# A change to a kernel

A Trainium2 kernel in raw Bass. Each change is traced through the code before it is run; then its result is given, and at the end why.

## The inputs

From the reference program:

~~~python
kernel_name = 'mk_adj_preln_d4_adj_r2_6878c0'
~~~

The reference program's inputs, by name, type and shape:

~~~text
x: float32 [128, 128, 128]
adj: float32 [128, 128, 128]
nodemask: float32 [128, 128]
L0_gnn_weight: float32 [256, 128]
L0_gnn_bias: float32 [128]
L1_gnn_weight: float32 [5, 128, 128]
L1_gnn_w_ih: float32 [384, 128]
L1_gnn_w_hh: float32 [384, 128]
L1_gnn_b_ih: float32 [384]
L1_gnn_b_hh: float32 [384]
L2_gnn_gamma: float32 [128]
L2_gnn_beta: float32 [128]
L2_gnn_W_self: float32 [128, 128]
L2_gnn_W_neigh: float32 [128, 128]
L3_gnn_eps: float32 [1]
L3_gnn_W1: float32 [128, 256]
L3_gnn_b1: float32 [256]
L3_gnn_W2: float32 [256, 128]
L3_gnn_b2: float32 [128]
~~~

## The kernel

This version passes the check below. Parts that the changes do not touch are left out, as marked.

~~~python
from contextlib import ExitStack
import concourse.bass as bass
from concourse import mybir
from concourse.alu_op_type import AluOpType as ALU
F32 = mybir.dt.float32
F16 = mybir.dt.float16
I32 = mybir.dt.int32
ACT = mybir.ActivationFunctionType
AX = mybir.AxisListType.X
P = 128
GRAPHS = 128
GB = 4
RING = 4
NG = GRAPHS // GB
W = GB * P
# ... lines 16 to 28 left out
NQ = NG // SLOTS
def after(eng, sem, value):
    if not (isinstance(value, int) and value <= 0):
        eng.wait_ge(sem, value)
def staggered(eng, stages, then=(), shift=0):
    def plain(part, t):
        for lag, stage in part:
            if 0 <= t - lag < NG:
                stage((t - lag) // RING, (t - lag) % RING)
    def head_of(part):
        head = max(lag for lag, _ in part) + RING
        return head + -head % RING
    def looped(part):
        head = head_of(part)
        with eng.Fori(0, (NG - head) // RING) as i:
            for u in range(RING):
                for lag, stage in part:
                    k = head + u - lag
                    stage(i + k // RING, k % RING)
    for t in range(head_of(stages)):
        plain(stages, t)
    looped(stages)
    if then:
        for t in range(NG, NG + shift + head_of(then)):
            plain(stages, t)
            plain(then, t - NG - shift)
        looped(then)
        stages = then
    for t in range(NG, NG + head_of(stages) - RING):
        plain(stages, t)
def at_ticks(tasks):
    def stage(q, b):
        if isinstance(q, int) and RING * q + b in tasks:
            tasks[RING * q + b]()
    return 0, stage
def dma_count(q, b, back):
    return (b - back) % RING, 16 * (q + (b - back) // RING + 1)
def cols(tile, g, j=None):
    return tile[:, bass.ds(g * W, W)] if j is None else tile[:, bass.ds(g * W + j * P, P)]
def graphs(ap):
    return ap.rearrange("p (b d) -> p b d", b=GB)
def statistics(nc, dve, x_of, stats, stats_done, mv, moments_done, var, var_ready, nth):
    def raw():
        for j in range(GB):
            last = nc.vector.bn_stats(stats[:, j, :], x_of(j))
        last.then_inc(stats_done, 1)
    def moments():
        dve.wait_ge(stats_done, nth)
        nc.vector.nop(nofuse=True)
        for j in range(GB):
            last = nc.vector.bn_aggr(mv[:, j, :], stats[:, j, :])
        last.then_inc(moments_done, 1)
    def variance():
        dve.wait_ge(moments_done, nth)
        nc.vector.tensor_scalar(var, mv[:, :, 1], LN_EPS, None, ALU.add).then_inc(var_ready, 1)
    return raw, moments, variance
def per_node(ap):
    return ap.to_broadcast([P, GB, P])
def layer0(nc, c):
    x, adjT, pattern, sums = c["x"], c["adjT"], c["pattern"], c["sums"]
    with ExitStack() as ctx:
        sb = lambda name, shape, dt=F32: ctx.enter_context(nc.sbuf_tensor(name, shape, dt))
        sem = lambda name: ctx.enter_context(nc.semaphore(name))
        ring = lambda name, n, shape, dt=F32: [sb(f"l0_{name}{b}", shape, dt) for b in range(n)]
        ps = lambda name, shape: ctx.enter_context(nc.psum_tensor(name, shape, F32))
        wcat = sb("l0_wcat", [P, 2, P])
        bias = sb("l0_bias", [P, 1, P])
        adj = ring("adj", RING, [P, GB, P])
        hn = ring("hn", RING, [P, GB, P])
        hT = ring("hT", 2, [P, GB, P])
        aT = ring("aT", 2, [P, GB, P])
        u = ring("u", 2, [P, GB, P + 1])
        pre = ring("pre", 2, [P, GB, P])
        stats = ring("stats", 2, [P, GB, 6])
        mv = ring("mv", 2, [P, GB, 2])
        var = ring("var", 2, [P, GB])
        rstd = ring("rstd", RING, [P, GB])
        rinv = ring("rinv", 2, [P, GB])
        psA, psH = ps("l0_psA", [P, GB, P]), ps("l0_psH", [P, GB, P])
        ps1 = ps("l0_ps1", [P, GB, 2 * P])
# ... lines 109 to 115 stand in the diff
        msg_from = scratch_from + flat_weights
        msgT = adjT[:, msg_from:msg_from + LAYERS * P].rearrange("p (l k) -> p l k", l=LAYERS)
        ihT = adjT[:, msg_from + LAYERS * P:msg_from + (LAYERS + GATES) * P]
        fold = [ps2[0][:, 0], ps2[0][:, 1], ps2[1][:, 0], ps2[1][:, 1],
                ps1[:].rearrange("p (t j) d -> p t (j d)", t=2)[:, 0]]
        ext = sb("ext", [P, 2])
        ext_all = sb("ext_all", [P, 2])
        top = sb("top", [P, 4])
        wscale = sb("wscale", [P, 1])
        bih = sb("bih", [P, GATES])
        bhh = sb("bhh", [P, GATES])
        fold_loaded = sem("fold_loaded")
        gates_loaded, ident0, ident_ok, folded, copied, extremes, spread, link, split_done = (
            sem(n) for n in "gates_loaded ident0 ident_ok folded copied extremes spread link split_done".split())
        w_loaded = sem("l0_w_loaded")
        x_loaded = [sem(f"x_loaded{b}") for b in range(RING)]
# ... lines 132 to 146 stand in the diff
                for dst, src in ((wide[:, LAYERS, :], c["hhT_in"]), (bih[:], c["bih_in"]),
                                 (bhh[:], c["bhh_in"]), (c["mask"][:], c["mask_in"])):
                    sp.dma_start(dst, src).then_inc(gates_loaded, 16)
                sp.dma_start(wcat[:], c["l0_w_in"].rearrange("(t k) o -> k t o", t=2)).then_inc(w_loaded, 16)
                sp.dma_start(bias[:, 0], c["l0_b_in"]).then_inc(w_loaded, 16)
            def scratch_free():
                sp.wait_ge(split_done, 1)
            def load(q, b):
                g = RING * q + b
                after(sp, stats_done, g - 3)
# ... lines 157 to 163 stand in the diff
                  .then_inc(adj_loaded[b], 16)
            def keep(q, b):
                g = RING * q + b
                sp.wait_ge(aT_done, g + 1)
                nc.sync.nop(nofuse=True)
                sp.dma_start(graphs(cols(adjT, g)), aT[b % 2][:]).then_inc(kept[b], 16)
            staggered(sp, [(5, keep), (0, load), at_ticks({1: load_weights, RING + 7: scratch_free})])
            for b in range(RING):
                sp.wait_ge(kept[b], 16 * NG // RING)
        @block.gpsimd
        def _(pool):
            def centre(q, b):
                g = RING * q + b
                pool.wait_ge(var_ready, g + 1)
                nc.gpsimd.tensor_tensor(rstd[b][:], var[b % 2][:], c["minus_half"][:], ALU.pow)\
                  .then_inc(rstd_ready, 1)
                after(pool, rows_turned, g - 3)
                nc.gpsimd.tensor_tensor(hn[b][:], graphs(cols(x, g)), per_node(mv[b % 2][:, :, 0:1]),
                                        ALU.subtract).then_inc(centred, 1)
            def add_bias(q, b):
                g = RING * q + b
                pool.wait_ge(own_done, g + 1)
                nc.gpsimd.tensor_tensor(pre[b % 2][:], pre[b % 2][:], bias[:].to_broadcast([P, GB, P]),
                                        ALU.add).then_inc(biased, 1)
            def reduce_extremes():
                pool.wait_ge(extremes, 2)
                nc.gpsimd.partition_all_reduce(ext_all[:], ext[:], P,
                                               bass.bass_isa.ReduceOp.absmax).then_inc(spread, 1)
            nc.gpsimd.memset(c["ident"][:], 0.0).then_inc(ident0, 1)
            pool.wait_ge(ident0, 1)
            nc.gpsimd.affine_select(out=c["ident"][:], in_=c["ident"][:], compare_op=ALU.not_equal, fill=1.0,
                                    base=0, pattern=[[-1, P]], channel_multiplier=1).then_inc(ident_ok, 1)
            pool.wait_ge(ones_set, 4)
            staggered(pool, [(6, add_bias), (1, centre), at_ticks({8: reduce_extremes})])
        @block.vector
        def _(dve):
            def of(q, b):
                g = RING * q + b
                return statistics(nc, dve, lambda j: cols(x, g, j), stats[b % 2], stats_done, mv[b % 2],
                                  moments_done, var[b % 2][:], var_ready, g + 1)
            def raw(q, b):
                g = RING * q + b
                dve.wait_ge(x_loaded[b], dma_count(q, b, 0)[1])
                after(dve, centred, g - 1)
                of(q, b)[0]()
            def binary(q, b):
                g = RING * q + b
# ... lines 211 to 225 stand in the diff
                g = RING * q + b
                dve.wait_ge(sums_done, g + 1)
                nc.vector.tensor_scalar(rinv[b % 2][:], sums[:, bass.ds(g * 2 * GB, GB)], ROW_EPS, None, ALU.add)\
                  .then_inc(row_done, 1)
            def inverse(q, b):
                dve.wait_ge(row_done, RING * q + b + 1)
                nc.vector.reciprocal(rinv[b % 2][:], rinv[b % 2][:]).then_inc(rinv_done, 1)
            def gather(q, b):
                g = RING * q + b
                dve.wait_ge(biased, g + 1)
                dve.wait_ge(rinv_done, g + 1)
                for j in range(GB):
                    last = nc.vector.scalar_tensor_tensor(pre[b % 2][:, j, :], of_graph(b, j)[:, 0:P],
                                                          rinv[b % 2][:, j:j + 1], pre[b % 2][:, j, :],
                                                          ALU.mult, ALU.add)
                last.then_inc(gathered, 1)
            def close(q, b):
                g = RING * q + b
                dve.wait_ge(gathered, g + 1)
                nc.vector.scalar_tensor_tensor(cols(x, g), pre[b % 2][:].rearrange("p b d -> p (b d)"), 0.0,
                                               cols(x, g), ALU.max, ALU.add).then_inc(x_done, 1)
            flat = wide.rearrange("p l e -> p (l e)")
            w_hi, w_lo = (c[n][:].rearrange("p l e -> p (l e)") for n in ("w_hi", "w_lo"))
            count = [0]
            def linked(ins):
                count[0] += 1
                ins.then_inc(link, 1)
                dve.wait_ge(link, count[0])
            def copy_folded():
                for l in range(LAYERS):
                    dve.wait_ge(folded, l + 1)
                    nc.vector.tensor_copy(wide[:, l, :], fold[l][:, 0:GATES * P]).then_inc(copied, 1)
            def extreme(side, op):
                def task():
                    dve.wait_ge(copied, LAYERS)
                    dve.wait_ge(gates_loaded, 4 * 16)
                    nc.vector.tensor_reduce(ext[:, side:side + 1], flat, AX, op).then_inc(extremes, 1)
                return task
            def scales():
                dve.wait_ge(spread, 1)
                linked(nc.vector.tensor_tensor(top[:, 1:2], ext_all[:, 0:1], ext_all[:, 1:2], ALU.max))
                linked(nc.vector.tensor_scalar(top[:, 2:3].bitcast(I32), top[:, 1:2].bitcast(I32), 0x7F800000,
                                               None, ALU.bitwise_and))
                linked(nc.vector.tensor_scalar(top[:, 0:1], top[:, 2:3], 2.0 ** -60, None, ALU.max))
                linked(nc.vector.reciprocal(top[:, 3:4], top[:, 0:1]))
                linked(nc.vector.tensor_scalar(wscale[:], top[:, 3:4], SW, None, ALU.mult))
                nc.vector.tensor_scalar(c["gscale"][:], top[:, 0:1], 1.0 / (SW * SH), None, ALU.mult)
                nc.vector.tensor_scalar(c["bhn"][:], bhh[:, 2:3], wscale[:], SH, ALU.mult, ALU.mult)
                nc.vector.tensor_tensor(c["brz"][:], bih[:, 0:2], bhh[:, 0:2], ALU.add)
                nc.vector.tensor_copy(c["bin"][:], bih[:, 2:3])
            def split_high():
                linked(nc.vector.tensor_scalar(w_hi, flat, wscale[:], None, ALU.mult))
            def split_low():
                nc.vector.scalar_tensor_tensor(w_lo, flat, wscale[:], w_hi, ALU.mult, ALU.subtract)\
                  .then_inc(split_done, 1)
            nc.vector.memset(c["minus_half"][:], -0.5).then_inc(ones_set, 1)
            nc.vector.memset(c["ones"][:], 1.0).then_inc(ones_set, 1)
            for b in range(2):
                nc.vector.memset(u[b][:, :, P:P + 1], 1.0).then_inc(ones_set, 1)
# ... lines 285 to 291 stand in the diff
        def _(act):
            def scale(q, b):
                g = RING * q + b
                act.wait_ge(centred, g + 1)
                act.wait_ge(rstd_ready, g + 1)
                for j in range(GB):
                    last = nc.scalar.activation(hn[b][:, j, :], hn[b][:, j, :], ACT.Copy,
                                                scale=rstd[b][:, j:j + 1])
                last.then_inc(rows_ready, 1)
            def turned(q, b):
                g = RING * q + b
                act.wait_ge(rows_turned, g + 1)
                after(act, first_done, g - 1)
                nc.scalar.activation(hT[b % 2][:], psH[:], ACT.Relu).then_inc(hT_done, 1)
                act.wait_ge(adj_turned, g + 1)
# ... lines 307 to 313 stand in the diff
                after(act, second_done, g - 1)
                nc.scalar.activation(u[b % 2][:, :, 0:P], ps1[:, :, P:2 * P], ACT.Copy).then_inc(u_done, 1)
                after(act, x_done, g - 1)
                nc.scalar.activation(pre[b % 2][:], ps1[:, :, 0:P], ACT.Copy).then_inc(own_done, 1)
            for dst, src in ((msgT, c["msgT_in"].rearrange("l k c -> k l c")), (ihT, c["ihT_in"])):
                act.dma_start(dst, src).then_inc(fold_loaded, 16)
            staggered(act, [(4, turned), (5, products), (2, scale)])
            act.wait_ge(own_done, NG)
        @block.tensor
        def _(pe):
            def turn(q, b):
                g = RING * q + b
                pe.wait_ge(adj_loaded[b], dma_count(q, b, 0)[1])
                after(pe, aT_done, g)
                for j in range(GB):
                    last = nc.tensor.transpose(psA[:, j, :], adj[b][:, j, :], c["ident"][:])
                last.then_inc(adj_turned, 1)
                pe.wait_ge(rows_ready, g + 1)
                after(pe, hT_done, g)
# ... lines 333 to 345 stand in the diff
                after(pe, own_done, g)
                for j in range(GB):
                    last = nc.tensor.matmul(ps1[:, j, :], hT[b % 2][:, j, :],
                                            wcat[:].rearrange("k t o -> k (t o)"), start=True, stop=True)
                last.then_inc(first_done, 1)
            def second(q, b):
# ... lines 352 to 358 stand in the diff
                last.then_inc(second_done, 1)
            pe.wait_ge(fold_loaded, 2 * 16)
            for l in range(LAYERS):
                nc.tensor.matmul(fold[l][:, 0:GATES * P], msgT[:, l, :], ihT, start=True, stop=True)\
                  .then_inc(folded, 1)
            pe.wait_ge(w_loaded, 32)
# ... lines 365 to 371 stand in the diff
    with ExitStack() as ctx:
        sb = lambda name, shape, dt=F32: ctx.enter_context(nc.sbuf_tensor(name, shape, dt))
        sem = lambda name: ctx.enter_context(nc.semaphore(name))
        ps = lambda name: ctx.enter_context(nc.psum_tensor(name, [P, W], F32))
        state = [sb(f"state{j}", [P, W]) for j in range(SLOTS)]
        state_hi = [sb(f"state_hi{j}", [P, W], F16) for j in range(SLOTS)]
        state_lo = [sb(f"state_lo{j}", [P, W], F16) for j in range(SLOTS)]
        node_hi = [sb(f"node_hi{b}", [P, W], F16) for b in range(2)]
        node_lo = [sb(f"node_lo{b}", [P, W], F16) for b in range(2)]
        agg_hi = [sb(f"agg_hi{b}", [P, W], F16) for b in range(2)]
        agg_lo = [sb(f"agg_lo{b}", [P, W], F16) for b in range(2)]
        cand = [sb(f"cand{b}", [P, W]) for b in range(2)]
        zgate = [sb(f"zgate{b}", [P, W]) for b in range(2)]
        diff = sb("diff", [P, W])
        rows = sb("rows", [P, W])
        stats = sb("l1_stats", [P, GB, 6])
        left_words = pattern[:].bitcast(F32)
        left_stats = lambda group, j: left_words[:, bass.ds(group * (W // 2) + 6 * j, 6)]
        mv = sb("l1_mv", [P, SLOTS, GB, 2])
        var = sb("l1_var", [P, SLOTS, GB])
        rstd = sb("l1_rstd", [P, SLOTS, GB])
        psT = [ps(f"psT{b}") for b in range(2)]
        psQ = [ps(f"psQ{b}") for b in range(2)]
        psR, psZ, psI, psH = ps("psR"), ps("psZ"), ps("psI"), ps("psHn")
        (r_ready, z_ready, i_ready, h_ready, r_done, z_done, reset_done, pre_done, n_done, diff_done,
         gated, state_new) = (sem(n) for n in (
             "r_ready z_ready i_ready h_ready r_done z_done reset_done pre_done n_done diff_done "
             "gated state_new").split())
        (turned, node_hi_done, node_ready, agg_ready, agg_hi_done, agg_split, state_hi_done,
         state_ready) = (sem(n) for n in (
             "turned node_hi_done node_ready agg_ready agg_hi_done agg_split state_hi_done state_ready").split())
        (stats_done, moments_done, var_ready, rstd_ready, centred, rows_ready, out_turned, out_done) = (
            sem("l1_" + n) for n in (
                "stats_done moments_done var_ready rstd_ready centred rows_ready out_turned out_done").split())
        left_stats_done, x_stats_kept = sem("left_stats_done"), sem("x_stats_kept")
        no_sum_done, sums_safe, roots_done = sem("no_sum_done"), sem("sums_safe"), sem("roots_done")
        block = ctx.enter_context(nc.Block())
        def place(q, k):
            nth = k * STAGGER % SLOTS
            since = k - STAGGER * nth
            group = SLOTS * (q + since // QUAD) + nth
            busy = not isinstance(group, int) or 0 <= group < NG
            return busy, since % QUAD < SLOTS, group, since % QUAD // SLOTS
        def steps_before(q, k):
            if isinstance(q, int):
                return sum(place(0, p)[0] for p in range(QUAD * q + k))
            return q * QUAD + (k - EMPTY)
        def quads(eng, step):
            for k in range(QUAD):
                step(0, k)
            with eng.Fori(1, NQ - 1) as q:
                for k in range(QUAD):
                    step(q, k)
            for k in range(QUAD + STAGGER * (SLOTS - 1) - 1):
                step(NQ - 1, k)
        def enters(q, k, by):
            busy, new, group, _ = place(q, k + by)
            return busy and new, group
        def last_start(q, k):
            past = next(p for p in range(1, QUAD) if place(q, k - p)[1])
            return past, place(q, k - past)[2]
        def statistics_at(q, k, later):
            nth, odd = divmod(k - later - STATS_FROM, 2)
            if odd or not 0 <= nth < SLOTS or (isinstance(q, int) and q >= NQ - 1):
                return None
            return SLOTS * (q + 1) + nth, nth
        @block.tensor
        def _(pe):
            def gate(bank, gate_at, layer, hi, lo, start, stop):
                w_at = bass.ts(gate_at, P)
                nc.tensor.matmul(bank[:], w_hi[:, layer, w_at], hi, start=start, stop=False)
                nc.tensor.matmul(bank[:], w_hi[:, layer, w_at], lo, start=False, stop=False)
                return nc.tensor.matmul(bank[:], w_lo[:, layer, w_at], hi, start=False, stop=stop)
            def turn(bank, src):
                for j in range(GB):
                    last = nc.tensor.transpose(bank[:, bass.ts(j, P)], src[:, bass.ts(j, P)], c["ident"][:])
                return last
            def transposes(q, k):
                busy, new, group, _ = place(q, k)
                b = k % 2
                if new:
                    left = group - SLOTS
                    if not (isinstance(left, int) and left < 0):
# ... lines 455 to 457 left out
                        turn(psT[b], state[k % SLOTS]).then_inc(out_turned, 1)
                    if busy:
                        pe.wait_ge(rows_ready, group + 1)
                        after(pe, node_ready, steps_before(q, k))
                        turn(psT[1 - b], rows).then_inc(turned, 1)
                elif busy:
# ... lines 464 to 466 left out
                    if past == 1 or isinstance(q, int):
                        pe.wait_ge(state_hi_done, steps_before(q, k - past + 1))
                    if past == 2 or isinstance(q, int):
                        after(pe, out_done, started - SLOTS + 1)
                    turn(psT[b], state[k % SLOTS]).then_inc(turned, 1)
            def aggregate(q, k):
# ... lines 473 to 478 left out
                for j in range(GB):
                    at = bass.ts(j, P)
# ... lines 481 to 511 left out
        def _(act):
            def node_high(q, k):
# ... lines 514 to 522 left out
                nc.scalar.activation(node_hi[b][:], rows[:] if new else psT[b][:], ACT.Copy, scale=SH)\
                  .then_inc(node_hi_done, 1)
            def first_state(q, k):
                if enters(q, k, 0)[0]:
                    slot, b = k % SLOTS, k % 2
                    act.wait_ge(turned, steps_before(q, k + 1))
                    nc.scalar.activation(state[slot][:], psT[1 - b][:], ACT.Copy)
                    nc.scalar.activation(state_hi[slot][:], psT[1 - b][:], ACT.Copy, scale=SH)\
                      .then_inc(state_hi_done, 1)
            def aggregate_hi(q, k):
                if place(q, k)[0]:
# ... lines 534 to 536 left out
                    nc.scalar.activation(agg_hi[b][:], psQ[b][:], ACT.Copy).then_inc(agg_hi_done, 1)
            def step(q, k):
# ... lines 539 to 555 left out
                if busy3 and not new3:
                    act.wait_ge(state_new, before)
                    slot = (k - 1) % SLOTS
                    nc.scalar.activation(state_hi[slot][:], state[slot][:], ACT.Copy, scale=SH)\
# ... lines 560 to 570 left out
        def _(pool):
# ... lines 572 to 576 left out
            def centre(q, k, group):
                nth = k * STAGGER % SLOTS
                if not (isinstance(group, int) and group == 0):
# ... lines 580 to 585 left out
            def root_of_sums(q, part):
                at = sums[:, bass.ds(q * 2 * GB * SLOTS + part * GB, GB)]
# ... lines 588 to 616 left out
        def _(dve):
            def of(group, nth):
                return statistics(nc, dve, lambda j: cols(x, group, j), stats, stats_done, mv[:, nth],
                                  moments_done, var[:, nth, :], var_ready, group + 1)
            def raw(group, nth):
                after(dve, moments_done, group)
                of(group, nth)[0]()
            def moments(group, nth):
                after(dve, centred, group - SLOTS + 1)
                _, moments_, variance_ = of(group, nth)
# ... lines 627 to 629 left out
            def make_rows(group, nth):
                dve.wait_ge(centred, group + 1)
                dve.wait_ge(rstd_ready, group + 1)
                for j in range(GB):
                    last = nc.vector.tensor_scalar(rows[:, bass.ts(j, P)], rows[:, bass.ts(j, P)],
# ... lines 635 to 654 left out
            def leave(group, b):
                dve.wait_ge(out_turned, group + 1)
                for j in range(GB):
                    last = nc.vector.scalar_tensor_tensor(
                        cols(x, group, j), psT[b][:, bass.ts(j, P)],
                        c["mask"][:, bass.ds(group * GB + j, 1)], cols(x, group, j), ALU.mult, ALU.add)
# ... lines 661 to 671 left out
            def step(q, k):
# ... lines 673 to 693 left out
                if new2 and not (isinstance(group2, int) and group2 < SLOTS):
# ... lines 695 to 699 left out
                if not (isinstance(q, int) and q == 0):
# ... lines 701 to 706 left out
            nc.vector.tensor_scalar(no_sum[:], sums[:], 0.0, None, ALU.is_equal).then_inc(no_sum_done, 1)
# ... lines 708 to 710 left out
            nc.vector.tensor_tensor(sums[:], sums[:], no_sum[:], ALU.add).then_inc(sums_safe, 1)
# ... lines 712 to 720 left out
            left_raw(NG - 1)
            dve.wait_ge(left_stats_done, NG)
            dve.wait_ge(z_ready, NG * LAYERS)
            nc.vector.tensor_copy(c["x_stats"].rearrange("p (g m) -> p g m", m=6 * GB),
                                  left_words.rearrange("p (g w) -> p g w", g=NG)[:, :, 0:6 * GB])\
              .then_inc(x_stats_kept, 1)
            dve.wait_ge(x_stats_kept, 1)
def layers_2_and_3(nc, c):
    HID = 2
    SHIFT = 2
    x, adjT, sums = c["x"], c["adjT"], c["sums"]
    with ExitStack() as ctx:
# ... lines 733 to 735 left out
        ps = lambda name, shape: ctx.enter_context(nc.psum_tensor(name, shape, F32))
        wcat = sb("l2_wcat", [P, 2, P])
        gb = sb("l2_gb", [P, 2])
        has_sum = sb("l2_has_sum", [P, NG * 2 * GB])
        rows = ring("rows", RING, [P, GB, P])
        xn = ring("xn", RING, [P, GB, P])
        aS_u = sb("aS_u", [P, 2, 2, W])
# ... lines 743 to 757 left out
        ps2 = [ps(f"l2_ps2{b}", [P, GB, P]) for b in range(2)]
        (w_loaded, w_link, w_ready, fetched, moments_done, inner_ready, rows_ready,
         stats2_done, moments2_done, var2_ready, rstd2_ready, centred, xn_ready, aS_ready, xn_turned, xnT_done,
         first_done, u_done, own_done, second_done, pre_done, abs_done, exp_done, log_done, soft_done,
         x_done) = (
            sem("l2_" + n) for n in (
                "w_loaded w_link w_ready fetched moments_done inner_ready rows_ready "
                "stats2_done moments2_done var2_ready rstd2_ready centred xn_ready aS_ready xn_turned xnT_done "
                "first_done u_done own_done second_done pre_done abs_done exp_done log_done soft_done "
# ... lines 767 to 787 left out
        psG, psO = [flat(tile) for tile in psX], ps2
        psA = [tile[:].rearrange("p (t j) d -> p t (j d)", t=HID) for tile in ps1]
        block = ctx.enter_context(nc.Block())
        @block.sync
        def _(sp):
            sp.dma_start(wcat[:, 0, :], c["l2_ws_in"]).then_inc(w_loaded, 16)
            sp.dma_start(wcat[:, 1, :], c["l2_wn_in"]).then_inc(w_loaded, 16)
            sp.dma_start(gb[:], c["l2_gb_in"]).then_inc(w_loaded, 16)
            for dst, src in ((w1[:], c["l3_w1_in"].rearrange("k (t o) -> k t o", t=HID)),
# ... lines 797 to 799 left out
                sp.dma_start(dst, src).then_inc(w3_loaded, 16)
            def store(q, b):
                g = RING * q + b
                sp.wait_ge(out_ready, g + 1)
                sp.dma_start(c["out"][bass.ts(g, GB)].rearrange("b n d -> n b d"), out[b][:])\
                  .then_inc(stored[b], 16)
            staggered(sp, [(0, store)])
            for b in range(RING):
                sp.wait_ge(stored[b], 16 * NG // RING)
        @block.gpsimd
        def _(pool):
# ... lines 811 to 821 left out
            def scale_adj(q, b):
                g = RING * q + b
                if isinstance(q, int) and q == 0:
                    pool.wait_ge(w_ready, 1)
                after(pool, second_done, g - 1)
                s_in = sums[:, bass.ds(g * 2 * GB, GB)].rearrange("p (j o) -> p j o", o=1)
# ... lines 828 to 839 left out
            def loops(q, b):
                g = RING * q + b
                if isinstance(q, int) and q == 0:
                    pool.wait_ge(loop_ready, GB)
                    pool.wait_ge(centred, NG)
                    pool.wait_ge(stats2_done, NG)
# ... lines 846 to 852 left out
            staggered(pool, [(10, add), (2, centre), (2, root2), (5, scale_adj)],
                      [(7, add_b2), (0, root3), (1, loops)], SHIFT)
        @block.vector
        def _(dve):
            def fetch(q, b):
                g = RING * q + b
                after(dve, moments_done, g - 1)
                nc.vector.tensor_copy(stats[b % 2][:], c["x_stats"][:, bass.ds(g * 6 * GB, 6 * GB)])\
                  .then_inc(fetched, 1)
            def moments(q, b):
# ... lines 863 to 867 left out
                for j in range(GB):
                    last = nc.vector.bn_aggr(mv[b % 2][:, j, :], stats[b % 2][:, bass.ts(j, 6)])
# ... lines 870 to 901 left out
            def outer(q, b):
                g = RING * q + b
                dve.wait_ge(second_done, g + 1)
                dve.wait_ge(own_done, g + 1)
                for j in range(GB):
                    last = nc.vector.scalar_tensor_tensor(pre[b][:, j, :], ps2[b % 2][:, j, :],
                                                          sums[:, bass.ds(g * 2 * GB + GB + j, 1)],
# ... lines 909 to 935 left out
            def finish3(q, b):
                g = RING * q + b
                dve.wait_ge(projected, g + 1)
                if isinstance(q, int) and q == 0:
                    dve.wait_ge(pre_done, NG)
                before, count = dma_count(q, b, RING)
                after(dve, stored[before], count)
# ... lines 943 to 951 left out
            def factors():
# ... lines 953 to 956 left out
                nc.vector.tensor_tensor(sums[:], sums[:], has_sum[:], ALU.mult).then_inc(w_link, 1)
                dve.wait_ge(w_link, 2)
                outer_part = sums[:].rearrange("p (g t j) -> p g t j", t=2, j=GB)[:, :, 1, :]
                nc.vector.tensor_scalar(outer_part, outer_part, -1.0, None, ALU.mult).then_inc(w_ready, 1)
                dve.wait_ge(w_ready, 1)
            staggered(dve, [(9, finish), (1, clip), (0, fetch), (7, outer), (1, raw2), (0, moments),
# ... lines 963 to 966 left out
        def _(act):
            def scale(q, b):
# ... lines 969 to 971 left out
                for j in range(GB):
                    last = nc.scalar.activation(xn[b][:, j, :], xn[b][:, j, :], ACT.Copy,
                                                scale=rstd2[b][:, j:j + 1])
                last.then_inc(xn_ready, 1)
            def turned(q, b):
                g = RING * q + b
                act.wait_ge(xn_turned, g + 1)
                after(act, first_done, g - 1)
                nc.scalar.activation(xnT[b % 2][:], psX[b % 2][:], ACT.Identity, bias=gb[:, 1:2],
                                     scale=gb[:, 0:1]).then_inc(xnT_done, 1)
            def products(q, b):
                g = RING * q + b
                act.wait_ge(first_done, g + 1)
                after(act, second_done, g - 1)
                nc.scalar.activation(u[b % 2][:], ps1[b % 2][:, :, P:2 * P], ACT.Copy).then_inc(u_done, 1)
                after(act, pre_done, g - 3)
                nc.scalar.activation(own[b][:], ps1[b % 2][:, :, 0:P], ACT.Copy).then_inc(own_done, 1)
# ... lines 989 to 999 left out
            def mixed_rows(q, b):
                g = RING * q + b
                act.wait_ge(mixed, g + 1)
                if isinstance(q, int) and q == 0:
                    act.wait_ge(first_done, NG)
                after(act, hidden, g - 1)
                nc.scalar.activation(gT[b % 2][:], psG[b % 2][:], ACT.Copy).then_inc(gT_done, 1)
            def hidden_rows(q, b):
                g = RING * q + b
                act.wait_ge(hidden, g + 1)
                if isinstance(q, int) and q == 0:
                    act.wait_ge(second_done, NG)
                after(act, projected, g - 1)
                for t in range(HID):
                    last = nc.scalar.activation(hid[b % 2][:, t, :], psA[b % 2][:, t, :], ACT.Relu,
# ... lines 1015 to 1019 left out
            staggered(act, [(4, turned), (8, magnitude), (3, scale), (8, exponential), (5, products),
# ... lines 1021 to 1023 left out
        def _(pe):
            def turn(q, b):
# ... lines 1026 to 1031 left out
            def first(q, b):
                g = RING * q + b
                pe.wait_ge(xnT_done, g + 1)
                after(pe, own_done, g - 1)
# ... lines 1036 to 1038 left out
                last.then_inc(first_done, 1)
            def second(q, b):
                g = RING * q + b
                pe.wait_ge(u_done, g + 1)
                pe.wait_ge(aS_ready, g + 1)
                after(pe, pre_done, g - 1)
                for j in range(GB):
                    last = nc.tensor.matmul(ps2[b % 2][:, j, :], aS[b % 2][:, j, :], u[b % 2][:, j, :],
                                            start=True, stop=True)
                last.then_inc(second_done, 1)
            def mix(q, b):
# ... lines 1050 to 1052 left out
                if isinstance(q, int) and q == 0:
                    pe.wait_ge(xnT_done, NG)
                after(pe, gT_done, g - 1)
                for j in range(GB):
                    last = nc.tensor.matmul(psG[b % 2][:, bass.ts(j, P)], rows3[b][:, j, :], aI[b][:, j, :],
                                            start=True, stop=True)
                last.then_inc(mixed, 1)
            def hide(q, b):
                g = RING * q + b
                pe.wait_ge(gT_done, g + 1)
                if isinstance(q, int) and q == 0:
                    pe.wait_ge(own_done, NG)
                after(pe, hid_done, g - 1)
                for t in range(HID):
                    last = nc.tensor.matmul(psA[b % 2][:, t, :], w1[:, t, :], gT[b % 2][:], start=True, stop=True)
                last.then_inc(hidden, 1)
            def project(q, b):
                g = RING * q + b
                pe.wait_ge(hid_done, g + 1)
                if isinstance(q, int) and q == 0:
                    pe.wait_ge(pre_done, NG)
                after(pe, summed, g - 1)
                for j in range(GB):
                    for t in range(HID):
                        last = nc.tensor.matmul(psO[b % 2][:, j, :], hid[b % 2][:, t, bass.ts(j, P)], w2[:, t, :],
# ... lines 1078 to 1081 left out
            staggered(pe, [(4, turn), (6, second), (5, first)], [(5, project), (3, hide), (2, mix)], SHIFT)
def gnn_stack_kernel(nc, c):
    with ExitStack() as ctx:
        sb = lambda name, shape, dt=F32: ctx.enter_context(nc.sbuf_tensor(name, shape, dt))
        c["x"] = sb("x", [P, NG * W])
        c["adjT"] = sb("adjT", [P, NG * W])
        c["sums"] = sb("sums", [P, NG * 2 * GB])
        c["no_sum"] = sb("no_sum", [P, NG * 2 * GB], mybir.dt.uint8)
        c["w_hi"] = sb("w_hi", [P, LAYERS + 1, GATES * P], F16)
        c["x_stats"] = c["w_hi"][:].rearrange("p l e -> p (l e)")[:, 0:2 * NG * GB * 6].bitcast(F32)
        c["ident"] = sb("ident", [P, P])
        c["ones"] = sb("ones", [P, 1])
# ... lines 1094 to 1099 left out
        with ExitStack() as until_layer2:
            early = lambda name, shape: until_layer2.enter_context(nc.sbuf_tensor(name, shape, F16))
            c["pattern"] = early("pattern", [P, NG * W])
# ... lines 1103 to 1106 left out
def kernel(**inputs):
# ... lines 1108 to 1112 left out
    spread = lambda v: np.ascontiguousarray(np.broadcast_to(np.tile(v, GB), (P, W)))
    arrays = {
        "x_in": a["x"], "adj_in": a["adj"],
# ... lines 1116 to 1133 left out
~~~

## The check

Each version is built for the chip and then run in the instruction-level simulator with its race detector on. The run must end, and the outputs must be finite and agree with the reference within bounds. A version can fail by a data race, a semaphore race, a deadlock, NaN or inf, wrong values, a read of memory that it has not written, or a refusal by the build. The simulator fills memory that was never written with NaN and refuses most reads of bytes that still belong to an earlier tile. The race detector takes semaphore waits and drains, with what follows from them, as order. Queue order serves between TensorE's matmuls and transposes, except in the row-tile case below; on another engine it does not order a compute instruction's write after an earlier compute instruction's read, whatever the distance. It also counts as data races, when nothing orders them, two engines on one PSUM bank and 32-partition quadrant, reads included; two matmuls from different row tiles of one tiling mode into one bank and quadrant; and two Pool instructions in which different Q7 cores both read or both write the same 16 partitions, the cores being counted from each operand's start partition. A wait on an engine's compute instruction covers its earlier compute instructions. Most reads of SBUF or PSUM bytes last written under another tensor's name are refused, padding included.

## Change 1, to the kernel above

~~~diff
--- before.py
+++ after.py
@@ -109,7 +109,6 @@
         ps2 = [ps(f"l0_ps2{b}", [P, 2, W]) for b in range(2)]
         of_graph = lambda b, j: ps2[b % 2][:, j // 2, bass.ds(j % 2 * (P + 1), P + 1)]
         row_part = lambda b: ps2[b % 2][:, :, 0:2 * (P + 1)].rearrange("p t (j d) -> p t j d", j=2)[:, :, :, P]
-        column_part = lambda b: ps2[b % 2][:, 1, W - GB:W]
         flat_weights = (LAYERS + 1) * GATES * P
         scratch_from = (NG - SCRATCH) * W
         wide = adjT[:, scratch_from:scratch_from + flat_weights].rearrange("p (l e) -> p l e", l=LAYERS + 1)
@@ -132,15 +131,13 @@
         adj_loaded = [sem(f"adj_loaded{b}") for b in range(RING)]
         kept = [sem(f"kept{b}") for b in range(RING)]
         (stats_done, moments_done, var_ready, rstd_ready, centred, rows_ready, pattern_done, rows_turned,
-         adj_turned, hT_done, aT_done, first_done, columns_ready, u_done, own_done, columns_done, sums_done,
+         adj_turned, hT_done, aT_done, first_done, u_done, own_done, sums_done,
          ones_set, biased, row_done, rinv_done, second_done, gathered, x_done) = (
             sem("l0_" + n) for n in (
                 "stats_done moments_done var_ready rstd_ready centred rows_ready pattern_done rows_turned "
-                "adj_turned hT_done aT_done first_done columns_ready u_done own_done columns_done "
+                "adj_turned hT_done aT_done first_done u_done own_done "
                 "sums_done ones_set biased row_done rinv_done second_done gathered x_done").split())
         block = ctx.enter_context(nc.Block())
-        def at_most_all(count):
-            return min(count, NG) if isinstance(count, int) else count
         @block.sync
         def _(sp):
             def load_weights():
@@ -157,7 +154,7 @@
                 nc.sync.nop(nofuse=True)
                 sp.dma_start(graphs(cols(x, g)), c["x_in"][bass.ts(g, GB)].rearrange("b n d -> n b d"))\
                   .then_inc(x_loaded[b], 16)
-                after(sp, columns_ready, g - 3)
+                after(sp, adj_turned, g - 3)
                 after(sp, pattern_done, g - 3)
                 nc.sync.nop(nofuse=True)
                 sp.dma_start(adj[b][:], c["adj_in"][bass.ts(g, GB)].rearrange("b n d -> n b d"))\
@@ -211,15 +208,9 @@
                 dve.wait_ge(adj_loaded[b], dma_count(q, b, 0)[1])
                 nc.vector.tensor_scalar(graphs(cols(pattern, g)), adj[b][:], 0.0, None, ALU.not_equal)\
                   .then_inc(pattern_done, 1)
-            def column_sums(q, b):
-                g = RING * q + b
-                dve.wait_ge(columns_ready, g + 1)
-                nc.vector.tensor_copy(sums[:, bass.ds(g * 2 * GB + GB, GB)], column_part(b))\
-                  .then_inc(columns_done, 1)
             def row_sums(q, b):
                 g = RING * q + b
                 dve.wait_ge(second_done, g + 1)
-                dve.wait_ge(columns_ready, at_most_all(g + 3))
                 nc.vector.tensor_copy(sums[:, bass.ds(g * 2 * GB, GB)].rearrange("p (t j) -> p t j", t=2),
                                       row_part(b)).then_inc(sums_done, 1)
             def safe_sums(q, b):
@@ -285,7 +276,7 @@
             weight_tasks = {2: copy_folded, 5: extreme(0, ALU.max), 7: extreme(1, ALU.min), 9: scales,
                             10: split_high, 11: split_low}
             staggered(dve, [(1, raw), (6, row_sums), (1, lambda q, b: of(q, b)[1]()), (6, safe_sums),
-                            (4, column_sums), (1, lambda q, b: of(q, b)[2]()), (6, inverse), (3, binary),
+                            (1, lambda q, b: of(q, b)[2]()), (6, inverse), (3, binary),
                             (6, gather), (6, close), at_ticks(weight_tasks)])
             dve.wait_ge(x_done, NG)
         @block.scalar
@@ -307,7 +298,10 @@
                 after(act, second_done, g - 1)
                 before, count = dma_count(q, b, 2)
                 after(act, kept[before], count)
-                nc.scalar.activation(aT[b % 2][:], psA[:], ACT.Copy).then_inc(aT_done, 1)
+                for j in range(GB):
+                    last = nc.scalar.activation(aT[b % 2][:, j, :], psA[:, j, :], ACT.Copy,
+                                                accum_out=sums[:, bass.ds(g * 2 * GB + GB + j, 1)])
+                last.then_inc(aT_done, 1)
             def products(q, b):
                 g = RING * q + b
                 act.wait_ge(first_done, g + 1)
@@ -333,13 +327,6 @@
                 for j in range(GB):
                     last = nc.tensor.transpose(psH[:, j, :], hn[b][:, j, :], c["ident"][:])
                 last.then_inc(rows_turned, 1)
-            def columns(q, b):
-                g = RING * q + b
-                after(pe, columns_done, g - 1)
-                for j in range(GB):
-                    last = nc.tensor.matmul(column_part(b)[:, j:j + 1], adj[b][:, j, :], c["ones"][:],
-                                            start=True, stop=True)
-                last.then_inc(columns_ready, 1)
             def first(q, b):
                 g = RING * q + b
                 pe.wait_ge(hT_done, g + 1)
@@ -352,7 +339,6 @@
                 g = RING * q + b
                 pe.wait_ge(u_done, g + 1)
                 after(pe, gathered, g - 1)
-                pe.wait_ge(columns_done, g + 1)
                 for j in range(GB):
                     last = nc.tensor.matmul(of_graph(b, j), aT[b % 2][:, j, :], u[b % 2][:, j, :],
                                             start=True, stop=True)
@@ -365,7 +351,7 @@
             pe.wait_ge(ident_ok, 1)
             pe.wait_ge(ones_set, 4)
             pe.wait_ge(copied, LAYERS)
-            staggered(pe, [(4, turn), (6, second), (4, columns), (5, first)])
+            staggered(pe, [(4, turn), (6, second), (5, first)])
 def layer1(nc, c):
     x, pattern, w_hi, w_lo, sums, no_sum = (c[n] for n in "x pattern w_hi w_lo sums no_sum".split())
     R_, Z_, N_ = range(GATES)
~~~

### Trace

1. The hunks in order.
 - `column_part` goes; it named `ps2[b % 2][:, 1, W - GB:W]`.
 - Semaphores `columns_ready` and `columns_done` go from both name lists, and `at_most_all` goes.
 - SP `load`: the gate before refilling `adj[b]` becomes `adj_turned, g - 3`.
 - DVE: `column_sums` is deleted; `row_sums` loses its wait on `columns_ready`.
 - The DVE stage list loses `(4, column_sums)`.
 - ACT `turned`: one Copy `psA` to `aT` becomes four, each with `accum_out` into one column of `sums`.
 - PE: stage `columns` is deleted; `second` loses its wait on `columns_done`; the stage list loses `(4, columns)`.

2. Names. The left tuple now has eight names up to `rows_turned`, seven from `adj_turned` to `sums_done`, and seven from `ones_set` to `x_done`: 22. The string has eight, then `adj_turned hT_done aT_done first_done u_done own_done` (six), then eight from `sums_done`: 22, in the same order. The unpacking holds. Every printed layer 0 use of the removed names is in a removed line.

3. Does the new value equal the old one? The old matmul had `adj[b][:, j, :]` stationary and ones moving, so `adj.T @ ones`: partition d receives the sum of column d. Now `psA[:, j, :]` is the transpose of `adj[b][:, j, :]`, so partition d holds column d along the free axis. The Trainium skill, in its ScalarE activation tables page, says that the accumulator output adds the fp32 results along the free dim. That is the same column sum. The destination `g * 2 * GB + GB + j` was `ds(g * 2 * GB + GB, GB)`: g = 0 gives columns 4..7, g = 16 gives 132..135, g = 31 gives 252..255 of 256. All 128 values are covered, none out of bounds.

4. Is the operand legal? The input is fp32 PSUM and the outputs are fp32 SBUF, which ScalarE may access. `sums[:, ds(..., 1)]` is [P, 1]. In the loop, g is a register expression, so the address is dynamic. The 4-byte alignment is kept because offsets count fp32 elements. The Trainium skill does not say whether the accumulator output takes a register address. It also does not say whether each ACTIVATE starts its accumulator afresh. A carried accumulator would make column j = 1 hold j = 0 too. The call passes no flag asking for continuation; the ordinary meaning, one sum per call, fits the line. This stays a residual risk rather than a finding.

5. ACT order in `turned`. For g = 0: wait `adj_turned >= 1`, waits on `second_done` and `kept` are skipped or nonpositive, then four Copies; the last increments `aT_done` to 1. For g = 10, b = 2: `second_done >= 9` covers the second of group 8, the previous reader of `aT[0]`; `dma_count(2, 2, 2)` gives `kept[0] >= 48`, the third use of that ring semaphore, which is group 8. For g = 31: `second_done >= 30` and `kept[1] >= 128`, group 29. Thus each `aT` slot is free before all four pieces, as the waits stand before the loop. Does moving the increment to the fourth Copy leave the first three uncovered? The check says that a wait on an engine's compute instruction covers its earlier compute instructions, so it does not.

6. `psA` overwrite. PE `turn` for g waits `aT_done >= g`; for g = 1 that is the fourth Copy of group 0. PE therefore writes the `psA` bank only after all four reads. Conversely, ACT waits `adj_turned >= g + 1`, incremented by the last transpose of the group. PE and ACT never meet in that bank.

7. `adj[b]` refill. Load g = 4 writes `adj[0]` after `adj_turned >= 1` and `pattern_done >= 1`. The remaining printed readers of group 0's `adj[0]` are the four transposes and DVE `binary`; each is covered. At g = 31 it needs 28 and 28, group 27, slot 3. The removed `columns` was the only other printed reader. For `adj_loaded[b]`, both waiters of the previous round have passed before these increments, so the next DMA cannot mix counts under a pending wait.

8. `second` without `columns_done`. It reads `aT[b % 2]`, `u[b % 2]` and writes `ps2[b % 2]`. Its wait `u_done >= g + 1` is on an ACT instruction in `products(g)`, and the ACT list is `(4, turned), (5, products)`, so `turned(g)` is earlier on ACT and covered. The write at g = 2 waits `gathered >= 1`, after DVE's reads of group 0. `row_sums(0)` is earlier on DVE than `gather(0)`, so it is covered too. For g = 0 and 1 the banks held `fold`; PE waits `copied >= LAYERS` before the stages.

9. `row_sums` without its extra wait. The old wait kept PE's later `columns` writes away from the banks that DVE was reading. With `columns` gone, the only staged PE writer of `ps2[b % 2]` is `second`. `second(g + 1)` uses the other pair of banks, and `second(g + 2)` waits `gathered >= g + 1`. `row_sums` itself waits `second_done >= g + 1`. No PSUM conflict remains, and `ps2` keeps its two-bank shape in each buffer.

10. Could the removed DVE wait have ordered something else? `rinv[b % 2]` is rewritten in `safe_sums(g)` after reads in `gather(g - 2)`. `close(g - 2)` waits `gathered >= g - 1` on DVE before that, so queue order is not what protects it. `stats` depends on `centred`, `pre` on `biased` and `x_done`; neither uses the removed counts.

11. `sums` is now written by two engines: ACT columns 4..7 of each group, DVE columns 0..3. The bytes are disjoint, and DVE `safe_sums` reads only 0..3. Could layer 1's `tensor_scalar(no_sum[:], sums[:], ...)` race with ACT? `close(g)` follows `gathered`, which follows `biased`, which follows `own_done`, an ACT increment after `turned(g)`. DVE ends with `x_done >= 32`, so every accumulator write is ordered before that read.

12. Progress. At tick t, SP runs `keep(t - 5)` and then `load(t)`, whose new gate is `adj_turned >= t - 3`, from `turn(t - 4)`. The old gate came from `columns(t - 4)`, later in the same PE tick, so the new one is met no later. PE's and DVE's largest lag stays 6, so the head is 12 and the loop has 5 trips; DVE's weight tasks end at tick 11, inside the head. No cycle appears.

13. Forecast: it passes. The riskiest new access is the ACT write of `sums`, closed for layer 1 by `dve.wait_ge(x_done, NG)` through `own_done` and `biased`. The old reuse of `ps2` is closed by `after(pe, gathered, g - 1)`. The doubts left are the register-addressed accumulator operand and its reset for each call.

Verdict before the run: it passes the check (chance of passing: 84 in 100).

### Result

The version failed with a data race.

~~~text
RaceCondition: Single-core race (core 0)
WRITE(l0_rstd0) without proper synchronization with prior op READ(l0_rstd0) which is Activation instruction #3, but this WRITE is only synchronized with Activation instructions through #0.
Prior Instruction I-1235 : ACT Activation wait:S[l0_rstd_ready]>=1 out=[dt.float32@l0_hn0_set:[[512, 128], [1, 128]]] in=[dt.float32@l0_hn0_set:[[512, 128], [1, 128]], 0, dt.float32@l0_rstd0_set:[[4, 128], [1, 1]], 0] func=ActivationFunctionType.Copy 
Current Instruction I-345 :  PL TensorTensor wait:S[l0_var_ready]>=5 out=[dt.float32@l0_rstd0_set:[[4, 128], [1, 4]]] in=[dt.float32@l0_var0_set:[[4, 128], [1, 4]], dt.float32@minus_half_set:[[4, 128], [1, 4]]] op=AluOpType.pow  update:S[l0_rstd_ready]++1
~~~

## Trying a fix

Pool's write of `rstd[0]` in `centre(4)`, which waits `var_ready` >= 5, is not ordered after ACT's read in `scale(0)`, which waits `rstd_ready` >= 1. That read is ACT instruction #3; the write is ordered only through #0. Pool's `after(pool, rows_turned, g - 3)` stands below the write, so it guards only `hn`. Formerly DVE `column_sums(0)` at tick 4 waited `columns_ready` >= 1, from PE after `turn(0)` had waited `rows_ready` >= 1, and `variance(4)` followed at tick 5. Removing `(4, column_sums)` cut that path. Groups 4 and 5 are exposed; from group 6, `row_sums(g - 6)` waits on `second(g - 6)`, which follows `turn(g - 4)` on PE. The repair must supply `scale(g - 4)` before the write; Pool's existing wait does so when moved up.

~~~diff
--- before.py
+++ after.py
@@ -173,7 +173,7 @@
                 g = RING * q + b
                 pool.wait_ge(var_ready, g + 1)
+                after(pool, rows_turned, g - 3)
                 nc.gpsimd.tensor_tensor(rstd[b][:], var[b % 2][:], c["minus_half"][:], ALU.pow)\
                   .then_inc(rstd_ready, 1)
-                after(pool, rows_turned, g - 3)
                 nc.gpsimd.tensor_tensor(hn[b][:], graphs(cols(x, g)), per_node(mv[b % 2][:, :, 0:1]),
                                         ALU.subtract).then_inc(centred, 1)
~~~

For g = 4 Pool now waits `rows_turned` >= 1, and `turn(0)` waited `rows_ready` >= 1, on the last of the four ACT reads; g = 5 follows alike. `hn` keeps its guard. No cycle arises, since `turn(g - 4)` needs only earlier groups and the same wait already preceded `centred`. The rings `stats`, `mv`, `var`, `rinv`, `u` and `pre` keep their waits. The register-addressed `accum_out` and its reset remain the main risk. Chance of passing: 85 in 100.

The patched version passed the check.

The run confirms that moving the wait clears the race; it tested no narrower wait, and the patched version was not run on a chip. The patch cures the fault. It adds order to the `pow` of group 4 alone, which now also waits for PE's transposes of group 0; from group 5 `var_ready` already implied the moved wait. The cause's "Groups 4 and 5 are exposed" is false: `row_sums(0)` precedes `variance(5)` in DVE tick 6, and `second(0)` follows `turn(2)`, so only group 4 was exposed.

## Why change 1 failed

By the check, queue order within one engine says nothing about another engine's earlier read, so reusing a ring slot needs a semaphore path from that read to the write. Before the change that path was borrowed from a DVE stage that touches no `rstd`. The new SP gate cannot replace it: `adj_turned` is incremented before `turn` waits for ACT's rows. A chip is exposed too: the Trainium skill's overview calls unsynced concurrent access a real hazard.

The trace in hindsight. Step 10 asked the right question, "Could the removed DVE wait have ordered something else?", but tested only `rinv`, `stats` and `pre`. It then closed on "neither uses the removed counts", as if only direct users of a semaphore depended on it. It never visited `rstd`, whose reuse depended on those counts through `var_ready`.

Listing what `var_ready >= 5` still implies would have shown it. `variance(4)` follows `raw(4)`, which waits `centred >= 3` and `x_loaded[0]`. `centred` comes from Pool, and the x load's gate is `stats_done`. None of these reaches an ACT Copy of `scale(0)`.

Step 12 noted that the old gate came "later in the same PE tick" and used this only for progress. The same fact meant that `adj_turned` promises less than `columns_ready`. Step 13 ranked the ACT write of `sums` as the riskiest access and left the accumulator operand as the doubt; the message concerns neither.

To carry over. When a stage is deleted, trace what its wait implied for later increments on the same engine, then recheck every ring buffer whose reuse rests on those increments, even when the buffer and its writer are untouched.
